# A change to a kernel

A Trainium2 kernel in Tile. Each change is traced through the code before it is run; then its result is given, and at the end why.

## The inputs

From the reference program:

~~~python
kernel_name = 'mk_conv_preact_d4_conv_nchw32_7c7f18'
~~~

The reference program's inputs, by name, type and shape:

~~~text
x: float32 [16, 32, 128, 128]
L0_conv_W2: float32 [128, 32]
L0_conv_b2: float32 [128]
L0_conv_W1: float32 [128, 32, 2]
L0_conv_b1: float32 [128]
L1_conv_weight: float32 [32, 32, 3, 3]
L2_conv_weights1: float32 [32, 32, 32, 32]
L3_conv_conv1_w: float32 [32, 160, 3, 3]
L3_conv_conv1_b: float32 [32]
L3_conv_conv2_w: float32 [32, 32, 3, 3]
L3_conv_conv2_b: float32 [32]
L3_conv_conv3_w: float32 [32, 32, 3, 3]
L3_conv_conv3_b: float32 [32]
L3_conv_conv4_w: float32 [32, 32, 3, 3]
L3_conv_conv4_b: float32 [32]
L3_conv_conv5_w: float32 [32, 32, 3, 3]
L3_conv_conv5_b: float32 [32]
L3_conv_conv6_w: float32 [32, 32, 3, 3]
L3_conv_conv6_b: float32 [32]
L3_conv_conv7_w: float32 [32, 32, 3, 3]
L3_conv_conv7_b: float32 [32]
L3_conv_deconv1_w: float32 [32, 32, 2, 2]
L3_conv_deconv1_b: float32 [32]
L3_conv_deconv2_w: float32 [32, 32, 2, 2]
L3_conv_deconv2_b: float32 [32]
L3_conv_deconv3_w: float32 [32, 32, 2, 2]
L3_conv_deconv3_b: float32 [32]
~~~

## The kernel

This version passes the check below. Parts that the changes do not touch are left out, as marked.

~~~python
import copy
from contextlib import ExitStack
import concourse.bass as bass
import concourse.tile as tile
from concourse import bass_isa, mybir
F32 = mybir.dt.float32
F16 = mybir.dt.float16
I32 = mybir.dt.int32
AF = mybir.ActivationFunctionType
ALU = mybir.AluOpType
AX = mybir.AxisListType
PSUM = bass.MemoryType.PSUM
B, C, H, W = 16, 32, 128, 128
HW = H * W
CHW = C * HW
NG = 4
M1 = 32
RND = 12582912.0
OPERATORS = (
    ((-1.0, -1.0, 0.0), (-1.0, 0.0, 1.0), (0.0, 1.0, 1.0)),
    ((-3.0, -5.0, 0.0), (-5.0, 0.0, 5.0), (0.0, 5.0, 3.0)),
    ((2.0, 0.0, 2.0), (0.0, -8.0, 0.0), (2.0, 0.0, 2.0)),
# ... lines 23 to 25 left out
GRAM_AT = {(0, 0): 204, (0, 1): 240, (1, 1): 276, (126, 126): 312, (126, 127): 348, (127, 127): 384}
GRAM = 420
def bc_view(t, g):
    return t.rearrange("b c h w -> (b c) (h w)")[g * 128 : (g + 1) * 128]
def bcast(ap, dim, n):
    dims = [list(x) for x in ap.ap]
    dims.insert(dim, [0, n])
    return bass.AP(ap.tensor, ap.offset, dims)
def inv_sqrt(nc, pool, v, n, eps):
    a = pool.tile([128, n], F32, name="is_a")
    nc.vector.tensor_scalar(a, v, eps, None, ALU.add)
    s = pool.tile([128, n], F32, name="is_s")
    nc.scalar.activation(s, a, AF.Sqrt)
    y = pool.tile([128, n], F32, name="is_y")
    nc.vector.reciprocal(y, s)
    t = pool.tile([128, n], F32, name="is_t")
# ... lines 42 to 46 left out
def norm_stats(nc, pool, ps, mv, n, avg, eps):
    mean = pool.tile([128, n], F32, name="ns_mean")
    nc.vector.tensor_copy(mean, mv[:, :, 0])
    p1 = ps.tile([128, 512], F32, name="acc")
    nc.tensor.matmul(p1[:, :n], avg, mean, start=True, stop=True)
    m = pool.tile([128, n], F32, name="ns_m")
    nc.vector.tensor_copy(m, p1[:, :n])
    d = pool.tile([128, n], F32, name="ns_d")
    nc.vector.tensor_sub(d, mean, m)
    nc.vector.tensor_mul(d, d, d)
    nc.vector.tensor_add(d, d, mv[:, :, 1])
    p2 = ps.tile([128, 512], F32, name="acc")
    nc.tensor.matmul(p2[:, :n], avg, d, start=True, stop=True)
    v = pool.tile([128, n], F32, name="ns_v")
    nc.vector.tensor_copy(v, p2[:, :n])
    return m, inv_sqrt(nc, pool, v, n, eps)
def kept_stats(nc, keep, pool, ps, mv, n, avg, eps, name):
    both = keep.tile([128, 2, n], F32, name=name)
    for i, v in enumerate(norm_stats(nc, pool, ps, mv, n, avg, eps)):
        nc.vector.tensor_copy(both[:, i], v)
    return both
def stage0(nc, tc, keep, cst, x, xs, w0, b1, b2, x1):
    T = 8
    NT = W // T
    F, I, G, O = range(4)
    KIND = {F: 1, I: 2, G: 3, O: 0}
    BANK = ((I, F), (O, G))
    with ExitStack() as ctx:
        sm = ctx.enter_context(tc.tile_pool(name="s0_sm", bufs=1))
        stat0 = sm.tile([128, NG, 32, 6], F32, name="stat0")
        mv = sm.tile([128, NG, 2], F32, name="mv0")
        with tc.tile_pool(name="s0_ld", bufs=4) as ld, tc.tile_pool(name="s0_ps", bufs=2, space=PSUM) as ps:
            for g in range(NG):
                for q in range(4):
                    t = ld.tile([128, 32 * W], F32, name="x_in")
                    nc.sync.dma_start(t, bc_view(x, g)[:, q * 32 * W : (q + 1) * 32 * W])
                    for k in range(8):
                        nc.vector.bn_stats(stat0[:, g, 8 * q + k, :], t[:, k * 512 : (k + 1) * 512])
                nc.vector.bn_aggr(mv[:, g, :], stat0[:, g].rearrange("p a b -> p (a b)"))
            m0, r0 = norm_stats(nc, sm, ps, mv, NG, cst["avg2_bc"], 1e-5)
        shift = sm.tile([128, NG], F32, name="shift0")
        nc.vector.scalar_tensor_tensor(shift, m0, -1.0, r0, ALU.mult, ALU.mult)
        wr = sm.tile([128, 3, 4, 32], F32, name="wr")
        for half in range(2):
            for n, kind in ((0, half), (1, 1 - half), (2, 2)):
                nc.sync.dma_start(
                    wr[64 * half : 64 * half + 64, n],
                    bass.AP(w0.tensor, w0.offset + 128 * kind, [[0, 2], [384, 32], [1, 128]]),
                )
        wb = sm.tile([128, 2, 4, 2, 32], F32, name="wb")
        wx = sm.tile([128, 4, 4, 32], F32, name="wx")
        for q in range(4):
            nc.vector.tensor_tensor(
                wx[:, q], bcast(wr[:, 2, KIND[q]], 1, 4), bcast(cst["m4_bc"], 2, 32), ALU.mult
            )
        for n in range(2):
            for q in range(4):
                nc.vector.tensor_tensor(wb[:, n, q], bcast(wr[:, n, q], 1, 2), bcast(cst["m2_b2"], 2, 32), ALU.mult)
        def weights(n, q):
            return wb[:, n, KIND[q]].rearrange("p b o -> p (b o)")
        bias1 = sm.tile([128, 4], F32, name="bias1")
        nc.sync.dma_start(bias1, b1)
        bias = sm.tile([128, 4], F32, name="bias2")
        nc.sync.dma_start(bias, b2)
        nc.vector.tensor_add(bias, bias, bias1)
        hs = [[sm.tile([128, T, 2, 2, H], F32, name=f"h_{c}_{i}") for i in range(2)] for c in range(2)]
        cs = [sm.tile([128, 2, H], F32, name=f"c_{c}") for c in range(2)]
        for c in range(2):
            nc.vector.memset(cs[c], 0.0)
            nc.gpsimd.memset(hs[c][1][:, T - 1], 0.0)
            for i in range(2):
                for pair in range(2):
                    nc.gpsimd.memset(hs[c][i][64 - 64 * pair : 128 - 64 * pair, :, pair, :, 0], 0.0)
        stat1 = sm.tile([128, NG, 32, 6], F32, name="stat1")
        xp = ctx.enter_context(tc.tile_pool(name="s0_x", bufs=2))
        rp = ctx.enter_context(tc.tile_pool(name="s0_r", bufs=2))
        gp = ctx.enter_context(tc.tile_pool(name="s0_g", bufs=2))
        with tc.tile_pool(name="s0_gps", bufs=2, space=PSUM) as gps:
            for ch in range(NT):
                t0 = T * ch
                n = min(t0 + T + 2, H)
                xn = xp.tile([128, NG, T, H], F32, name="xn")
                res = rp.tile([128, NG, T, H], F32, name="res")
                for g in range(NG):
                    nc.sync.dma_start(
                        xn[:, g].rearrange("p t h -> p (t h)"), bc_view(xs, g)[:, t0 * H : (t0 + T) * H]
                    )
                    v = xn[:, g, :, : t0 + T]
                    nc.scalar.activation(v, v, AF.Identity, bias=shift[:, g : g + 1], scale=r0[:, g : g + 1])
                    nc.sync.dma_start(
                        res[:, g].rearrange("p t h -> p (t h)"), bc_view(x, g)[:, t0 * H : (t0 + T) * H]
                    )
                for c in range(2):
                    new = n - t0 - 2
                    if ch:
                        for v in [hs[c][(ch - 1) % 2][:, T - 1, pair] for pair in range(2)] + [cs[c]]:
                            last = v[:, :, t0 + 1]
                            nc.gpsimd.tensor_copy(v[:, :, t0 + 2 : n], bcast(last, 2, new))
                for j in range(T):
                    t = t0 + j
                    for c in range(2):
                        h_in = hs[c][ch % 2][:, j - 1] if j else hs[c][(ch - 1) % 2][:, T - 1]
                        h_out, cell = hs[c][ch % 2][:, j], cs[c][:, :, :n]
                        pg = gps.tile([128, 2, 2, 2, H], F32, name=f"pg{c}")
                        place = {q: pg[:, i, k] for i, b in enumerate(BANK) for k, q in enumerate(b)}
                        for b in BANK:
                            for q in b:
                                nc.tensor.matmul(
                                    place[q][:, :, : t + 1],
                                    wx[:, q].rearrange("p b o -> p (b o)"),
                                    xn[:, 2 * c : 2 * c + 2, j, : t + 1],
                                    start=q == b[0],
                                    stop=False,
                                    skip_group_check=True,
                                )
                        for q in BANK[0] + BANK[1]:
                            for pair in range(2):
                                nc.tensor.matmul(
                                    place[q][64 * pair : 64 * pair + 64, :, :n],
                                    weights(pair, q),
                                    h_in[:, pair, :, :n],
                                    start=False,
                                    stop=True,
                                    skip_group_check=True,
                                )
                        gt = gp.tile([128, 4, 2, H], F32, name=f"gt{c}")
                        for q in (F, I, G, O):
                            nc.scalar.activation(
                                gt[:, q, :, :n],
                                place[q][:, :, :n],
                                AF.Tanh if q == G else AF.Sigmoid,
                                bias=bias[:, KIND[q] : KIND[q] + 1],
                            )
                        ig = gp.tile([128, 2, H], F32, name=f"ig{c}", bufs=1)
# ... lines 181 to 183 left out
                        th = gp.tile([128, 2, H], F32, name=f"th{c}")
                        nc.scalar.activation(th[:, :, :n], cell, AF.Tanh)
                        for pair in range(2):
                            own = slice(64 * pair, 64 * pair + 64)
                            other = slice(64 - 64 * pair, 128 - 64 * pair)
                            to = nc.gpsimd if pair else nc.vector
                            to.tensor_mul(
                                h_out[other, pair, :, 1:n], gt[own, O, :, : n - 1], th[own, :, : n - 1]
                            )
                            nc.vector.tensor_mul(h_out[own, pair, :, :n], gt[own, O, :, :n], th[own, :, :n])
                        for pair in range(2):
                            own = slice(64 * pair, 64 * pair + 64)
                            r = res[own, 2 * c : 2 * c + 2, j, :n]
                            nc.gpsimd.tensor_add(r, r, h_out[own, pair, :, :n])
                        if n < H:
                            r = res[:, 2 * c : 2 * c + 2, j, n:]
                            nc.gpsimd.tensor_add(r, r, bcast(h_out[:, 0, :, n - 1], 2, H - n))
                for g in range(NG):
                    flat = res[:, g].rearrange("p t h -> p (t h)")
                    for k in range(2):
                        nc.vector.bn_stats(stat1[:, g, 2 * ch + k, :], flat[:, k * 512 : (k + 1) * 512])
                    nc.sync.dma_start(bc_view(x1, g)[:, t0 * H : (t0 + T) * H], flat)
            for g in range(NG):
                nc.vector.bn_aggr(mv[:, g, :], stat1[:, g].rearrange("p a b -> p (a b)"))
        with tc.tile_pool(name="s0_ps2", bufs=2, space=PSUM) as ps:
            both = kept_stats(nc, keep, sm, ps, mv, NG, cst["avg2_bc"], 1e-5, "stats1")
            return both[:, 0], both[:, 1]
def jc_stats(nc, pool, ps, cst, v, n, name):
    rhs = pool.tile([128, n, 4], F32, name=f"{name}_r")
    nc.vector.tensor_tensor(rhs, bcast(v[:, :], 2, 4), bcast(cst["m4_bc"], 1, n), ALU.mult)
    p = ps.tile([128, 512], F32, name="acc")
    nc.tensor.matmul(p[:, : 4 * n], cst["sel_c"], rhs.rearrange("p g b -> p (g b)"), start=True, stop=True)
    out = pool.tile([128, 4 * n], F32, name=name)
    nc.vector.tensor_copy(out, p[:, : 4 * n])
    return out
def jc_rows(t, b, half, at=0, rows=16):
    first = t.offset + b * CHW + (64 * half + at) * W
    return bass.AP(t.tensor, first, [[16 * W, 4], [HW, C], [1, rows * W]])
class Weave:
    def __init__(self, work):
        self.work, self.pending = work, None
        self.now = self.base = self.credit = self.hold = self.dve = self.act = 0.0
        self.finished, self.count, self.put_off = -1, 0, []
    def later(self, us, step):
        self.count += 1
        v = self.base + us, self.count, step
        self.put_off.append(v)
        return v
    def done(self, v):
        if v in self.put_off:
            self.put_off.remove(v)
            v[2]()
    def due(self, now):
        while self.put_off and min(self.put_off)[0] <= now:
            v = min(self.put_off)
            self.put_off.remove(v)
            self.base = v[0]
            v[2]()
        self.base = self.now
    def step(self):
        v = self.pending or next(self.work, None)
        self.pending = None
        if v is None:
            return False
        if isinstance(v, tuple):
            if v[1] > self.finished:
                self.pending = v
                return False
        elif v < 0:
            self.hold = -v
# ... lines 254 to 257 left out
    def advance(self, pe):
        us = (self.dve + self.act) / 2 - self.now
        self.now += us
        self.credit = min(self.credit + us - pe, 4.0)
        self.hold = max(self.hold - us, 0.0)
        self.due(self.now)
        if self.credit < 1.0:
            return
        while self.credit > 0 and not self.hold and self.step():
            pass
def drain(*weaves):
    live = list(weaves)
    while live:
        w = min(live, key=lambda w: w.now)
        w.spent = 0.0
        go = w.step()
        w.now += w.spent + w.hold
        w.hold = 0.0
        w.due(w.now if go else float("inf"))
        if not go:
            live.remove(w)
def keep_order(nc, tc, start):
    last = {}
    for i in nc.cur_bb.bb.instructions[start:]:
        if i.engine in last:
            tc.add_manual_dep(
                i,
                last[i.engine].name,
                mybir.DependencyInfo(mybir.DependencyClass.NoSync, mybir.DependencyReason.DATA),
                reason="order",
            )
        last[i.engine] = i
DVE_US, ACT_US, PE_US = 2.28, 7.1, 0.87
def rest(nc, tc, cst, sel16, bias, m1, r1, a, d, out):
    with ExitStack() as ctx:
        sm = ctx.enter_context(tc.tile_pool(name="s1_sm", bufs=1))
        stat = sm.tile([128, B, 8, 6], F32, name="stat2")
        with tc.tile_pool(name="s1_ps0", bufs=2, space=PSUM) as ps:
            first = Differences(nc, sm, ps, cst, sel16, m1, r1, a["adder_w"], d, stat)
        bg = ctx.enter_context(tc.tile_pool(name="b_ps", bufs=4, space=PSUM))
        after = After(nc, tc, "left", sm, bg, cst, bias, a, d, stat, out)
        weave = after.weave = Weave(after.work(range(NG - 1)))
        start = len(nc.cur_bb.bb.instructions)
        with ExitStack() as front:
# ... lines 302 to 304 left out
        end.side, end.ps = "right", ctx.enter_context(tc.tile_pool(name="c_ps", bufs=4, space=PSUM))
        end.weave = Weave(end.work([NG - 1]))
        end.weave.now, end.weave.finished = weave.now, B - 1
        drain(weave, end.weave)
class Differences:
    R = 64
    P = W + 2
    def __init__(self, nc, sm, ps, cst, sel16, m1, r1, w, d, stat):
        self.nc, self.sel16, self.d, self.stat = nc, sel16, d, stat
        P = self.P
        r128 = jc_stats(nc, sm, ps, cst, r1, NG, "r128")
        shift = jc_stats(nc, sm, ps, cst, m1, NG, "shift")
        nc.vector.tensor_scalar(r128, r128, 128.0, None, ALU.mult)
        nc.vector.scalar_tensor_tensor(shift, shift, -1.0, r128, ALU.mult, ALU.mult)
        qw = sm.tile([128, 72], F32, name="qw")
        nc.sync.dma_start(qw, w)
        top = sm.tile([128, 1], F32, name="top")
        nc.vector.tensor_reduce(top, qw, AX.X, ALU.max, apply_absolute_value=True)
        alltop = sm.tile([128, 1], F32, name="alltop")
        nc.gpsimd.partition_all_reduce(alltop, top, 128, bass_isa.ReduceOp.max)
        scale = sm.tile([128, 1], F32, name="scale")
        nc.vector.tensor_scalar(scale, alltop, 1.0 / 127.0, 1e-8, ALU.mult, ALU.max)
        nc.vector.tensor_scalar(scale, scale, 2.0**0.5, None, ALU.mult)
        nc.vector.tensor_scalar(scale.bitcast(I32), scale.bitcast(I32), 0x7F800000, None, ALU.bitwise_and)
        nc.vector.reciprocal(scale, scale)
        nc.vector.tensor_scalar(qw, qw, scale, -127.0, ALU.mult, ALU.max)
        nc.vector.tensor_scalar(qw, qw, 127.0, RND, ALU.min, ALU.add)
        nc.vector.tensor_scalar(qw, qw, RND, None, ALU.subtract)
        neg = sm.tile([128, 72], F32, name="neg")
        nc.vector.tensor_scalar(neg, qw, -1.0, None, ALU.mult)
        taps = sm.tile([128, 8], F32, name="taps")
        nc.vector.tensor_reduce(taps, qw.rearrange("p (f t) -> p f t", t=9), AX.X, ALU.add)
        tapb = sm.tile([128, 8, 4], F32, name="tapb")
        nc.vector.tensor_tensor(tapb, bcast(taps[:, :], 2, 4), bcast(cst["m4_bc"], 1, 8), ALU.mult)
        sumw = sm.tile([128, 1], F32, name="sumw")
        p = ps.tile([128, 512], F32, name="acc")
# ... lines 341 to 348 left out
        nc.vector.tensor_scalar(sumw, p[:, :1], 2.0**-7, None, ALU.mult)
        self.r128, self.shift, self.qw, self.neg, self.sumw = r128, shift, qw, neg, sumw
        self.ring = [sm.tile([128, 8, P], F16, name=f"qt{i}") for i in range(2)]
        for t in self.ring:
            nc.gpsimd.memset(t, 0.0)
        q_d = d["q"]
        for row in (0, H + 1):
# ... lines 356 to 359 left out
    def unquantised(self, b, i):
        t = self.xp.tile([128, 8 * W], F32, name="xq")
        self.nc.sync.dma_start(t, jc_rows(self.d["x1"], b, i // 2, 8 * (i % 2), 8))
        return t
    def scaled(self, b, t):
        self.nc.scalar.activation(t, t, AF.Identity, bias=self.shift[:, b : b + 1], scale=self.r128[:, b : b + 1])
        self.weave.act += 1.1
    def quantise(self, b, i, t):
        nc, P, q_d = self.nc, self.P, self.d["q"]
        qt = self.ring[i % 2]
        v = t.rearrange("p (r w) -> p r w", w=W)
        nc.vector.tensor_scalar(qt[:, :, 1 : W + 1], v, RND, RND, ALU.add, ALU.subtract)
        flat = qt.rearrange("p r w -> p (r w)")
        nc.vector.tensor_scalar(flat, flat, -127.0, 127.0, ALU.max, ALU.min)
        first = q_d.offset + (b * C * (H + 2) + 64 * (i // 2) + 8 * (i % 2) + 1) * P
        to = bass.AP(q_d.tensor, first, [[16 * P, 4], [(H + 2) * P, C], [1, 8 * P]])
        self.weave.later(4.0, lambda: nc.sync.dma_start(to, flat))
        self.weave.dve += 1.1
    def loaded(self, b, half):
        P, q_d = self.P, self.d["q"]
        q = self.qp.tile([128, self.R + 2, P], F16, name="q")
        first = q_d.offset + (b * C * (H + 2) + self.R * half) * P
        self.nc.sync.dma_start(q, bass.AP(q_d.tensor, first, [[0, 4], [(H + 2) * P, C], [1, (self.R + 2) * P]]))
        return q
    def residual(self, b, half):
        xr = []
        for i in range(2):
            xr.append(self.rp.tile([128, 8 * W], F32, name="xr1"))
            self.nc.sync.dma_start(xr[i], jc_rows(self.d["x1"], b, half, 8 * i, 8))
        return xr
# ... lines 390 to 396 left out
        def store():
            for i in range(2):
                nc.sync.dma_start(jc_rows(self.d["x2"], b, half, 8 * i, 8), xr[i])
            if half:
                self.weave.finished = b
        self.weave.later(6.0, store)
        self.weave.dve += 5.6
    def sums(self, acc, d, i):
        c = 1 if i % 3 == 1 else 0
        for k in range(4):
            for j in range(4):
                row = 16 * j + 4 * k
                self.nc.tensor.matmul(
                    acc[k][32 * j : 32 * j + 32, :],
                    self.sel16[:, i // 9, :],
                    d[:, row : row + 4, c : c + W],
                    start=False,
                    stop=i == 71,
                )
    def linear(self, acc, q):
        for tap in range(9):
            kh, kw = tap // 3, tap % 3
            for j in range(4):
                for k in range(4):
                    rows = slice(32 * k, 32 * k + 32)
                    row = 16 * j + 4 * k + kh
                    self.nc.tensor.matmul(
# ... lines 424 to 426 left out
                        start=tap == 0,
                        stop=False,
                    )
    def run(self, tc, ctx, weave):
        nc, R, P = self.nc, self.R, self.P
        self.weave = weave
        self.xp = ctx.enter_context(tc.tile_pool(name="s1_x", bufs=2, side="right"))
        self.rp = ctx.enter_context(tc.tile_pool(name="s1_r", bufs=2, side="right"))
        self.qp = ctx.enter_context(tc.tile_pool(name="s1_q", bufs=2, side="right"))
        dp = ctx.enter_context(tc.tile_pool(name="s1_d", bufs=2, side="right"))
        ps = ctx.enter_context(tc.tile_pool(name="s1_ps", bufs=4, space=PSUM))
# ... lines 438 to 442 left out
        before, following = None, self.loaded(0, 0)
        for b in range(B):
            for half in range(2):
                q = following
                late, ahead, xq = [], [], {}
                for i in range(72):
                    if i == 3:
# ... lines 450 to 452 left out
                        acc = [ps.tile([128, 512], F32, name="acc1") for _ in range(4)]
                        self.linear(acc, q)
                        for t, n in ahead:
                            self.sums(acc, t, n)
                    if i == 8 and (b, half) != (B - 1, 1):
                        following = self.loaded(b + half, 1 - half)
                    if i == 40:
                        xr = self.residual(b, half)
                    if half == 0 and b + 1 < B:
                        k = (i - 6) // 15
                        if 0 <= k < 4 and (i - 6) % 15 == 0:
                            xq[k] = self.unquantised(b + 1, k)
                        k = (i - 16) // 15
                        if 0 <= k < 4 and (i - 16) % 15 == 0:
                            self.scaled(b + 1, xq[k])
                        k = (i - 22) // 15
                        if 0 <= k < 4 and (i - 22) % 15 == 0:
                            self.quantise(b + 1, k, xq[k])
                    tap = i % 9
                    kh, kw = tap // 3, tap % 3
                    act = weave.act + ACT_US < weave.dve + DVE_US and 3 <= i < 68 and len(late) < 2
                    t = dp.tile([128, R, P], F16, name="d_act" if act else "d_dve", bufs=2 if act else 3)
                    src = q[:, kh : kh + R, :] if kw == 1 else q[:, kh : kh + R, kw : kw + W]
# ... lines 476 to 480 left out
                    else:
                        nc.vector.tensor_scalar(dst, src, self.qw[:, i : i + 1], 0.0, ALU.subtract, ALU.max)
                        weave.dve += DVE_US
                        while late and (i - late[0][2] > 4 or i == 71):
                            self.sums(*late.pop(0))
                        if i < 3:
# ... lines 487 to 494 left out
def normalised(nc, pool, ps, weave, mv, n, avg, eps, out):
    mean = pool.tile([128, n], F32, name="ns_mean")
    nc.vector.tensor_copy(mean, mv[:, :, 0])
    yield -2.0
    p = ps.tile([128, 512], F32, name="acc")
# ... lines 500 to 502 left out
    v = pool.tile([128, n], F32, name="ns_v")
# ... lines 504 to 507 left out
    p = ps.tile([128, 512], F32, name="acc")
# ... lines 509 to 513 left out
def inv_sqrt_into(nc, pool, weave, out, v, n, eps):
    a = pool.tile([128, n], F32, name="is_a")
    nc.vector.tensor_scalar(a, v, eps, None, ALU.add)
    i = pool.tile([128, n], I32, name="is_i")
    nc.vector.tensor_scalar(i, a.bitcast(I32), 1, None, ALU.arith_shift_right)
    nc.vector.tensor_scalar(i, i, -1.0, 1597463007.0, ALU.mult, ALU.add)
    y, t = i.bitcast(F32), pool.tile([128, n], F32, name="is_t")
# ... lines 521 to 526 left out
def replicated(nc, pool, src, n, name):
    wr = pool.tile([128, n, 32], F32, name=name)
    nc.sync.dma_start(wr, bass.AP(src.tensor, src.offset, [[0, 4], [n * 32, 32], [1, n * 32]]))
    return wr
MEET = {(0, 0): ((0, 1),), (0, 1): ((1, 0), (2, 1)), (1, 0): ((0, 0), (1, 1)), (1, 1): ((2, 0),)}
class Composed:
    def __init__(self, nc, sm, wts, deconv, conv, bd, bias, store):
        self.nc, self.bd, self.b3, self.store = nc, bd, bias, store
        self.names = deconv, conv
        self.wts = wts
        self.bias = sm.tile([128, 1], F32, name=f"b_{conv}")
    def compose(self, pool, ps):
# ... lines 539 to 541 left out
        p = ps.tile([128, 512], F32, name="acc")
# ... lines 543 to 562 left out
        t = pool.tile([128, 25, 32], F32, name="co_t")
# ... lines 564 to 573 left out
        p = ps.tile([128, 512], F32, name="acc")
# ... lines 575 to 578 left out
    def loaded(self, pool):
        u = copy.copy(self)
        u.t = pool.tile([128, 25, 32], F32, name=f"u_{self.names[1]}")
        self.nc.sync.dma_start(u.t.rearrange("p t o -> p (t o)"), self.store)
        return u
    def round(self, src, n, acc, pick):
        nc, t = self.nc, self.t
        for tap in range(4):
            for j in range(4):
                par, row, rows, o = pick(j)
                top, left = row + par // 2 + tap // 2, par % 2 + tap % 2
                for blk in range(4):
                    part = slice(32 * blk, 32 * blk + 32)
                    nc.tensor.matmul(
                        acc[blk][32 * j : 32 * j + 32, o : o + rows * n],
# ... lines 594 to 596 left out
                        stop=tap == 3,
                        skip_group_check=True,
                    )
            yield rows * n / 512 * 0.2 + 0.95
            if tap != 2:
                continue
            for j in range(4):
                par, row, rows, o = pick(j)
                pr, pc = par // 2, par % 2
                col = o + pc * (n - 1)
                parts = [(2 + pc, slice(col, (rows - 1) * n + col + 1, n), rows)]
                if row == 0 and pr == 0:
                    parts += [(0, slice(o, o + n), n), (4 + pc, slice(col, col + 1), 1)]
                if row + rows == n and pr == 1:
                    at = (rows - 1) * n
                    parts += [(1, slice(o + at, o + at + n), n), (6 + pc, slice(at + col, at + col + 1), 1)]
                for k, to, width in parts:
                    for blk in range(4):
                        part = slice(32 * blk, 32 * blk + 32)
                        b = self.bd[part]
                        nc.tensor.matmul(
                            acc[blk][32 * j : 32 * j + 32, to],
                            t[part, 16 + k, :],
                            bass.AP(b.tensor, b.offset, [list(b.ap[0]), [0, width]]),
                            start=False,
                            stop=False,
                            skip_group_check=True,
                        )
            yield 0.4
PARTS = {"all": ((0, 1, 2), (0, 1, 2), 0, 0, 5, 5, 1.0)}
# ... lines 627 to 636 left out
class After:
    def __init__(self, nc, tc, side, sm, ps, cst, bias, a, d, stat, out):
        self.nc, self.tc, self.side, self.ps, self.cst, self.bias = nc, tc, side, ps, cst, bias
        self.a, self.d, self.stat, self.out = a, d, stat, out
        store = [d["up"][i] for i in range(3)]
        self.up5 = Composed(nc, sm, a, "deconv1", "conv5", bias[:, 7:8], bias[:, 4:5], store[0])
        self.up6 = Composed(nc, sm, a, "deconv2", "conv6", bias[:, 8:9], bias[:, 5:6], store[1])
        self.up7 = Composed(nc, sm, a, "deconv3", "conv7", bias[:, 9:10], bias[:, 6:7], store[2])
    def pool(self, name, bufs=1):
        return self.tc.tile_pool(name=name, bufs=bufs, side=self.side)
    def work(self, groups):
        if 0 in groups:
            yield from self.prepare()
        for g in groups:
            with self.pool("g_sm") as sm:
                yield ("after", 4 * g + 3)
                yield -8.0
                self.stats3 = sm.tile([128, 2, 1], F32, name="stats3")
                yield from self.forward(g)
                with ExitStack() as kept:
                    yield from self.encoder(g, kept)
                    yield from self.last(g)
    def acc(self):
        return self.ps.tile([128, 512], F32, name="acc")
    def prepare(self):
# ... lines 662 to 665 left out
        with self.pool("f_sm") as pool:
            w1 = replicated(nc, pool, self.a["conv1"], 45, "w1")
            yield -20.0
            for k, op in enumerate(OPERATORS):
                t = pool.tile([128, 90, 32], F32, name="fold", bufs=2)
                nc.vector.memset(t, 0.0)
                src = w1[:, 9 * k : 9 * k + 9, :].rearrange("p (h w) o -> p h (w o)", w=3)
                for n, (th, tw, r0, c0, h, w, sign) in PARTS.items():
                    at, const = PART_AT[n]
                    v = t[:, at : at + h * w, :].rearrange("p (h w) o -> p h (w o)", w=w)
                    for ur in range(3):
                        for uc in range(3):
                            rows = [i for i in th if 0 <= i + ur - r0 < h]
                            cols = [i for i in tw if 0 <= i + uc - c0 < w]
                            if not op[ur][uc] or not rows or not cols:
                                continue
                            r, c = rows[0] + ur - r0, cols[0] + uc - c0
                            dst = v[:, r : r + len(rows), 32 * c : 32 * (c + len(cols))]
                            s = src[:, rows[0] : rows[-1] + 1, 32 * cols[0] : 32 * (cols[-1] + 1)]
# ... lines 685 to 694 left out
    def forward(self, g):
        nc, tc, cst, d, weave = self.nc, self.tc, self.cst, self.d, self.weave
        x2, xm_d, z_d = d["x2"], d["xm"], d["z"]
        with self.pool("t_m") as mp:
            mr = mp.tile([128, 2, 4, C], F32, name="mr")
            xs = mp.tile([128, 8, 16, 32], F32, name="xs")
            nc.gpsimd.memset(xs[:64, 4:], 0.0)
            nc.gpsimd.memset(xs[64:, :4], 0.0)
            with self.pool("t_t") as tp, ExitStack() as rows:
                xp = rows.enter_context(self.pool("t_x", 4))
                def load(n):
                    xh = xp.tile([128, 16, W], F32, name="xh")
                    first = x2.offset + (4 * g + n // 2) * CHW + 16 * (n % 2) * HW
                    nc.sync.dma_start(xh, bass.AP(x2.tensor, first, [[W, H], [HW, 16], [1, W]]))
                    return xh
                xh = [load(n) for n in range(4)]
                mv = tp.tile([128, 4, 2], F32, name="mv2")
                for i in range(4):
                    nc.vector.bn_aggr(mv[:, i, :], self.stat[:, 4 * g + i].rearrange("p a b -> p (a b)"))
                both = tp.tile([128, 2, 4], F32, name="both2")
                yield from normalised(nc, tp, self.ps, weave, mv, 4, cst["avg8_jc"], 1e-5, both)
                diag = tp.tile([32, 8, C], F32, name="diag")
# ... lines 717 to 724 left out
                def centred(n):
                    x, cs = xh[n], slice(16 * (n % 2), 16 * (n % 2) + 16)
                    nc.vector.tensor_tensor(x, x, bcast(mr[:, 0, n // 2, cs], 2, W), ALU.subtract)
                    weave.dve += 2.2
                def scaled(n, p):
                    cs = slice(16 * (n % 2), 16 * (n % 2) + 16)
                    t1 = tp.tile([128, 16, M1], F32, name="t1", bufs=2)
                    nc.vector.tensor_tensor(
                        t1, p.rearrange("p (c k) -> p c k", k=M1), bcast(mr[:, 1, n // 2, cs], 2, M1), ALU.mult
                    )
                    weave.dve += 0.7
                    t1s[n] = t1
                def second(n):
# ... lines 738 to 741 left out
                    def out():
                        xm = tp.tile([128, 4, M1], F32, name="xm", bufs=2)
                        nc.vector.tensor_copy(xm.rearrange("p q k -> p (q k)"), p[:, :128])
                        weave.dve += 0.3
                        first = xm_d.offset + (4 * g + n // 2) * 32768 + 16384 * (n % 2)
                        to = bass.AP(xm_d.tensor, first, [[32, 128], [4096, 4], [1, 32]])
                        weave.later(2.0, lambda: nc.sync.dma_start(to, xm))
                        if n % 2:
                            weave.later(6.0, lambda: self.modes(g, n // 2, tp, xs))
# ... lines 751 to 778 left out
    def modes(self, g, b, pool, xs):
        nc, weave, xm_d = self.nc, self.weave, self.d["xm"]
        xw = pool.tile([128, 16, 32], F32, name="xw", bufs=2)
        first = xm_d.offset + (4 * g + b) * 32768
        for half in range(2):
# ... lines 784 to 801 left out
    def weights(self, pool, i):
        w = pool.tile([128, 4, 16, C], F32, name="mix")
        self.nc.sync.dma_start(w, self.a["mix"][i])
        return w
    def mixing(self, g, xs, wp, wt):
# ... lines 807 to 824 left out
        zs = wp.tile([128, 2, 4, 4, 32], F32, name="zs", bufs=1)
        for half in range(2):
# ... lines 827 to 831 left out
        for half in range(2):
# ... lines 833 to 837 left out
    def back(self, g, load):
        nc, tc, cst, d, weave = self.nc, self.tc, self.cst, self.d, self.weave
        x2, x3, z_d = d["x2"], d["x3"], d["z"]
        with self.pool("t_z") as zp_, self.pool("t_r", 4) as rp:
            def rows(n):
                first = g * 4 * CHW + (4 * (n // 2) + 64 * (n % 2)) * W
                return lambda t: bass.AP(t.tensor, t.offset + first, [[HW, 128], [32 * W, 2], [1, 4 * W]])
            def residual(n):
                xr.append(rp.tile([128, 2, 4 * W], F32, name="xr2"))
                nc.sync.dma_start(xr[n], rows(n)(x2))
            xr = []
            stat = zp_.tile([128, 32, 6], F32, name="stat3")
            zi = zp_.tile([128, 32, 32], F32, name="zi")
# ... lines 851 to 858 left out
            o1 = zp_.tile([128, 32, 4, 32], F32, name="o1")
# ... lines 860 to 881 left out
            def take_out(n, pf):
                if n > 3:
                    weave.done(ready[n])
                for r in range(2):
                    v = xr[n][:, r]
                    nc.vector.scalar_tensor_tensor(v, pf[r], 2.0**-15, v, ALU.mult, ALU.add)
                for r in range(2):
                    nc.vector.bn_stats(stat[:, 2 * n + r, :], xr[n][:, r])
                weave.dve += 2.8
                weave.later(4.0, lambda: nc.sync.dma_start(rows(n)(x3), xr[n]))
                if n < 12:
                    ready[n + 4] = weave.later(10.0, lambda: residual(n + 4))
# ... lines 894 to 915 left out
            mv = zp_.tile([128, 1, 2], F32, name="mv3")
            nc.vector.bn_aggr(mv[:, 0, :], stat.rearrange("p a b -> p (a b)"))
            yield from normalised(nc, zp_, self.ps, weave, mv, 1, cst["avg2_bc"], 1e-5, self.stats3)
    def frames(self, g, pool):
        nc, x3, weave = self.nc, self.d["x3"], self.weave
        shift = []
        ring = [pool.tile([128, 20, W + 4], F32, name=f"xp{i}") for i in range(2)]
# ... lines 923 to 925 left out
        def parts(ch, half):
            lo, hi = max(16 * ch - 2 + 10 * half, 0), min(16 * ch + 8 + 10 * half, H)
            off = lo - (16 * ch - 2)
            return ring[ch % 2], lo, hi, ring[ch % 2][:, off : off + hi - lo, 2 : W + 2]
        def load(ch, half):
            t, lo, hi, v = parts(ch, half)
            nc.sync.dma_start(v, bc_view(x3, g).rearrange("p (h w) -> p h w", w=W)[:, lo:hi, :])
        def normalise(ch, half, us):
            t, lo, hi, v = parts(ch, half)
            def step():
                if not shift:
                    shift.append(pool.tile([128, 1], F32, name="fr_shift"))
# ... lines 938 to 952 left out
    def statistics(self, g, pool, frames, sides, out, tables):
        nc, cst, weave = self.nc, self.cst, self.weave
        load, normalise, chunk = frames
        ready = {(n // 2, n % 2): normalise(n // 2, n % 2, 0.5 + 4.0 * n) for n in range(4)}
        gm = [pool.tile([128, GRAM], F32, name="gm", bufs=2) for _ in range(2)]
        for k in range(2):
            nc.sync.dma_start(gm[k], self.a["gram"][:, k])
        f = pool.tile([128, 24], F32, name="es_f")
        ends = (slice(2, 4), slice(W, W + 2))
        yield -14.0
        gram = [self.acc() for _ in range(4)]
        def products(xp, l, rows, width, at, start, stop):
            n = (width + 4) * (rows.stop - rows.start)
            for j in range(0, W, width):
# ... lines 967 to 1006 left out
                def following(ch=ch, half=half):
                    load((ch + 2) % 8, half)
                    if ch + 2 < H // 16:
                        ready[ch + 2, half] = normalise(ch + 2, half, 18.0)
# ... lines 1011 to 1016 left out
        red = pool.tile([128, 5, 5], F32, name="es_red")
        t = pool.tile([128, 5, 24], F32, name="es_t")
        nc.vector.tensor_tensor(t, bcast(f[:, :], 1, 5), cst["edge_mean"].rearrange("p (k f) -> p k f", k=5), ALU.mult)
        nc.vector.tensor_reduce(red[:, 4, :], t, AX.X, ALU.add)
        for k in range(5):
            for blk in range(4):
                w = pool.tile([128, GRAM], F32, name="es_w", bufs=2)
# ... lines 1024 to 1027 left out
            if k < 3:
                gm[k % 2] = pool.tile([128, GRAM], F32, name="gm", bufs=2)
# ... lines 1030 to 1036 left out
        own = pool.tile([128, 4, 5], F32, name="es_own")
        sq = pool.tile([128, 5], F32, name="es_sq")
        nc.vector.tensor_tensor(own, p[:, :20].rearrange("p (b k) -> p b k", k=5), bcast(cst["m4_bc"], 2, 5), ALU.mult)
        nc.vector.tensor_reduce(sq, own.rearrange("p b k -> p k b"), AX.X, ALU.add)
        mean = pool.tile([128, 5], F32, name="es_mean")
        nc.vector.tensor_scalar(mean, q[:, :5], 1.0 / HW, None, ALU.mult)
        var = pool.tile([128, 5], F32, name="es_var")
# ... lines 1044 to 1047 left out
    def encoder(self, g, kept):
        nc, tc, cst, weave, bias = self.nc, self.tc, self.cst, self.weave, self.bias
        y2 = self.padded(kept.enter_context(self.pool("e_y2")), 32, "y2")
        with self.pool("e_in") as xp:
            frames = self.frames(g, xp)
            yield from self.back(g, frames[0])
            with self.pool("e_f") as fp:
                yield from self.first_layers(g, fp, frames, y2)
        rp = kept.enter_context(self.pool("e_y6"))
        with self.pool("e_c") as cp:
            yield from self.small_layers(cp, rp, None, y2)
    def first_layers(self, g, fp, frames, y2):
        nc, tc, weave = self.nc, self.tc, self.weave
        sides = fp.tile([128, H + 4, 4], F32, name="sides")
        ops = fp.tile([128, 2, 5], F32, name="ops")
        wf = fp.tile([128, 90, 32], F32, name="wf")
        b1 = fp.tile([128, 4], F32, name="b1")
        with self.pool("e_v", 3) as pool:
            v = []
            def table():
                k, half = len(v) // 2, len(v) % 2
                v.append(pool.tile([128, 45, 32], F32, name="v"))
                nc.sync.dma_start(
                    v[-1].rearrange("p t o -> p (t o)"), self.d["fold"][k, :, 1440 * half : 1440 * half + 1440]
                )
# ... lines 1073 to 1095 left out
        nc, tc, weave, bias = self.nc, self.tc, self.weave, self.bias
# ... lines 1097 to 1128 left out
        def pool_into(dst, n, b):
            def evict(r, rows, acc, blk):
                top, half = 1 + r // 2, rows // 2
                self.spread(
                    lambda part, j: dst[part, top + half * j : top + half * j + half, 1 : 1 + n // 2],
                    self.pooled(cp, acc, rows, n),
                    blk,
                    bias[:, b : b + 1],
                    nc.vector,
                )
            return evict
        def flat(r, rows, acc, blk):
            self.spread(
                lambda part, j: y4[part, 1 + r + rows * j : 1 + r + rows * j + rows, 1:17],
                acc.rearrange("p (r w) -> p r w", w=16),
                blk,
                bias[:, 3:4],
                nc.vector,
            )
# ... lines 1148 to 1173 left out
    def padded(self, pool, n, name):
        nc, t = self.nc, pool.tile([128, n + 2, n + 2], F32, name=name)
        nc.vector.memset(t[:, 0, :], 0.0)
        nc.vector.memset(t[:, n + 1, :], 0.0)
        nc.vector.memset(t[:, :, 0], 0.0)
        nc.vector.memset(t[:, :, n + 1], 0.0)
        self.weave.dve += 0.5
        return t
    def pooled(self, pool, a, rows, n):
        t = pool.tile([128, 128], F32, name="pooled", bufs=4)
        v = t[:, : rows * n // 4]
        src = a.rearrange("p (r a w b) -> p r w a b", a=2, b=2, w=n // 2)
        self.nc.vector.tensor_reduce(v, src, AX.XY, ALU.max)
        self.weave.dve += 0.65
        return v.rearrange("p (r w) -> p r w", w=n // 2)
    def spread(self, dst, src, blk, b, engine):
        nc, weave = self.nc, self.weave
        for j in range(4):
            d, s = dst(slice(32 * blk, 32 * blk + 32), j), src[32 * j : 32 * j + 32]
            bj = b[32 * j : 32 * j + 32]
            if engine is nc.vector:
                nc.vector.tensor_scalar(d, s, bj, None, ALU.add)
                weave.dve += 0.3
            else:
                nc.scalar.activation(d, s, AF.Identity, bias=bj)
                weave.act += 0.45
    def conv1(self, g, pool, frames, y1, sides, wf, b1):
        nc, tc, cst, weave, R = self.nc, self.tc, self.cst, self.weave, 16
        def tap_of(n, i):
            at, const = PART_AT[n]
            size = PARTS[n][4] * PARTS[n][5]
            return wf[:, const if i == size else at + i, :]
# ... lines 1206 to 1233 left out
        cut = pool.tile([128, 4, 2, 8, 4], F32, name="cut")
# ... lines 1235 to 1288 left out
            def spread(top=1 + R // 2 * ch, out=out):
                for blk in range(4):
                    self.spread(
                        lambda part, j: y1[part, top + 2 * j : top + 2 * j + 2, 1:65],
                        out[blk],
                        blk,
                        b1[:, blk : blk + 1],
                        nc.scalar,
                    )
# ... lines 1298 to 1302 left out
    def last(self, g):
        nc, tc, cst, weave = self.nc, self.tc, self.cst, self.weave
        with self.pool("l_y") as yp, self.pool("l_x", 2) as xp:
            y6 = self.y6
            up = self.up7.loaded(yp)
            def at(t, unit, j):
                first = t.offset + g * 4 * CHW + (32 * unit + 8 * j) * W
                return bass.AP(t.tensor, first, [[HW, 32], [CHW, 4], [1, 8 * W]])
            def load(unit):
                xr = xp.tile([128, 4, 8 * W], F32, name="xr3")
                for j in range(4):
                    nc.sync.dma_start(xr[32 * j : 32 * j + 32], at(self.d["x3"], unit, j))
                return xr
            xr = [load(0), load(1)]
            rhs = yp.tile([128, 2, 4], F32, name="l_rhs")
            nc.vector.tensor_tensor(rhs, bcast(self.stats3[:, :, 0], 2, 4), bcast(cst["m4_bc"], 1, 2), ALU.mult)
# ... lines 1319 to 1322 left out
            ms = yp.tile([128, 8], F32, name="l_ms")
            nc.vector.tensor_copy(ms, p[:, :8])
            mean, istd = ms[:, 0:4], ms[:, 4:8]
            one = yp.tile([128, 4], F32, name="l_one")
            nc.vector.tensor_scalar(one, istd, up.bias, 1.0, ALU.mult, ALU.add)
            yield -4.0
            def multiply(x, s, pr, blk):
                for pc in range(2):
                    v = x[:, blk].rearrange("p (r a w b) -> p r a w b", a=2, b=2, w=64)[:, :, pr, :, pc]
                    nc.vector.scalar_tensor_tensor(v, v, mean[:, blk : blk + 1], s[:, pc], ALU.subtract, ALU.mult)
                weave.dve += 1.0
            def done(x, unit):
                for blk in range(4):
                    nc.scalar.activation(x[:, blk], x[:, blk], AF.Identity, bias=mean[:, blk : blk + 1])
                weave.act += 4.4
                weave.later(14.0, lambda: store(x, unit))
            def store(x, unit):
                for j in range(4):
                    nc.sync.dma_start(at(self.out, unit, j), x[32 * j : 32 * j + 32])
                if unit < 2:
                    ready[unit] = weave.later(10.0, lambda: reload(unit))
            def reload(unit):
                xr[unit] = load(unit + 2)
            ready = [None, None]
            for unit in range(4):
                weave.done(ready[unit % 2])
                x = xr[unit % 2]
                for pr in range(2):
# ... lines 1351 to 1354 left out
                    for blk in range(4):
                        s = yp.tile([128, 2, 4, 64], F32, name="s", bufs=3)
# ... lines 1357 to 1372 left out
def reflections():
    import numpy as np
    s = np.zeros((3, H, H))
    for d in range(3):
        for p in range(H):
            q = p + d - 1
            s[d, p, -q if q < 0 else 2 * H - 2 - q if q >= H else q] += 1
    return s
def edge_mean():
    import numpy as np
    d = reflections().sum(1)[:, [0, 1, H - 2, H - 1]] - 1.0
    out = np.zeros((5, 24))
    for k, op in enumerate(OPERATORS):
        for i in range(3):
            for j in range(3):
                out[k, 0:4] += op[i][j] * d[i]
                out[k, 4:8] += op[i][j] * d[j]
                out[k, 8:] += op[i][j] * np.outer(d[i], d[j]).ravel()
    return out.astype(np.float32)
# ... lines 1392 to 1394 left out
    both = np.einsum("apr,bpq->abrq", s, s)
    out = np.zeros((128, 5, GRAM))
    def fill(k, m, width, at):
        for w in range(W):
            for q in range(width + 4):
                c = w // width * width - 2 + q
                if 0 <= c < W:
                    out[w, k, at + q] = m[w, c]
    for k, op in enumerate(OPERATORS):
        o = np.array(op)
        for r, r2, width, at in [(64, 64 + a, 64, 68 * a) for a in range(3)] + [(*v, 32, n) for v, n in GRAM_AT.items()]:
# ... lines 1406 to 1408 left out
def constants():
    import numpy as np
    p = np.arange(128)
    same = lambda a: (a[:, None] == a[None, :]).astype(np.float32)
# ... lines 1413 to 1415 left out
    parts = {
# ... lines 1417 to 1425 left out
        "edge_mean": np.tile(edge_mean().reshape(1, -1), (128, 1)),
        "cas": cas,
        "cas_t": np.tile(cas.T, (4, 1)),
    }
    at, n = {}, 0
    for name, a in parts.items():
        at[name] = (n, n + a.shape[1])
# ... lines 1433 to 1438 left out
def layout(v):
# ... lines 1440 to 1448 left out
    for i in (1, 2):
        a[f"b{i}"] = np.tile(v[f"L0_conv_b{i}"].reshape(4, C).T, (4, 1))
# ... lines 1451 to 1453 left out
    both = np.stack([modes, modes[:, :, neg][:, :, :, neg]]).reshape(2, C, C, 2, 16, 8, 4)
# ... lines 1455 to 1462 left out
    a["bias"] = np.stack([np.tile(v[f"L3_conv_{n}_b"], 4) for n in convs + deconvs], 1)
# ... lines 1464 to 1466 left out
def program(nc, tc, a, at, out):
    def scratch(name, *shape):
        return nc.dram_tensor(name, shape, F32, kind="Internal").ap()
    d = {f"x{i}": scratch(f"x{i}_d", B, C, H, W) for i in (1, 2, 3)}
    d["q"] = nc.dram_tensor("q_d", (B, C, H + 2, W + 2), F16, kind="Internal").ap()
# ... lines 1472 to 1475 left out
    with tc.tile_pool(name="keep", bufs=1) as keep:
        cw = keep.tile(list(a["consts"].shape), F32, name="cw")
        nc.scalar.dma_start(cw, a["consts"])
        cst = {n: cw[:, lo:hi] for n, (lo, hi) in at.items()}
        sel16 = keep.tile([128, 9, 32], F16, name="sel16")
        nc.scalar.dma_start(sel16, a["sel16"])
        bias = keep.tile([128, 10], F32, name="bias")
# ... lines 1483 to 1485 left out
def kernel(**inputs):
    import concourse.bacc as bacc
    from concourse.bass_utils import run_bass_kernel_spmd
    arrays, at = layout(inputs)
# ... lines 1490 to 1492 left out
    for n, t in arrays.items():
        a[n[3:-5]] = nc.dram_tensor(n, t.shape, mybir.dt.from_np(t.dtype), kind="ExternalInput").ap()
    out = nc.dram_tensor("out_0_dram", (B, C, H, W), F32, kind="ExternalOutput").ap()
# ... lines 1496 to 1500 left out
~~~

## The check

Each version is built for the chip and then run in the instruction-level simulator with its race detector on. The run must end, and the outputs must be finite and agree with the reference within bounds. A version can fail by a data race, a semaphore race, a deadlock, NaN or inf, wrong values, a read of memory that it has not written, or a refusal by the build. The simulator fills memory that was never written with NaN and refuses most reads of bytes that still belong to an earlier tile. Tile gives a tile its slot at its first write; tiles of one tag take their slots in the order in which the code first writes them, while other ready work may be reordered; a deadlock over slots is found when the kernel is built.

## Change 1, to the kernel above

~~~diff
--- before.py
+++ after.py
@@ -84,8 +84,13 @@
                         nc.vector.bn_stats(stat0[:, g, 8 * q + k, :], t[:, k * 512 : (k + 1) * 512])
                 nc.vector.bn_aggr(mv[:, g, :], stat0[:, g].rearrange("p a b -> p (a b)"))
             m0, r0 = norm_stats(nc, sm, ps, mv, NG, cst["avg2_bc"], 1e-5)
-        shift = sm.tile([128, NG], F32, name="shift0")
-        nc.vector.scalar_tensor_tensor(shift, m0, -1.0, r0, ALU.mult, ALU.mult)
+        norm = sm.tile([128, 2, NG], F32, name="norm0")
+        nc.vector.tensor_copy(norm[:, 0], r0)
+        nc.vector.scalar_tensor_tensor(norm[:, 1], m0, -1.0, r0, ALU.mult, ALU.mult)
+        swapped = sm.tile([128, 2, NG], F32, name="norm1")
+        nc.vector.tensor_copy(swapped[:64], norm[64:])
+        nc.vector.tensor_copy(swapped[64:], norm[:64])
+        norm = (norm, swapped)
         wr = sm.tile([128, 3, 4, 32], F32, name="wr")
         for half in range(2):
             for n, kind in ((0, half), (1, 1 - half), (2, 2)):
@@ -93,13 +98,8 @@
                     wr[64 * half : 64 * half + 64, n],
                     bass.AP(w0.tensor, w0.offset + 128 * kind, [[0, 2], [384, 32], [1, 128]]),
                 )
-        wb = sm.tile([128, 2, 4, 2, 32], F32, name="wb")
-        wx = sm.tile([128, 4, 4, 32], F32, name="wx")
-        for q in range(4):
-            nc.vector.tensor_tensor(
-                wx[:, q], bcast(wr[:, 2, KIND[q]], 1, 4), bcast(cst["m4_bc"], 2, 32), ALU.mult
-            )
-        for n in range(2):
+        wb = sm.tile([128, 3, 4, 2, 32], F32, name="wb")
+        for n in range(3):
             for q in range(4):
                 nc.vector.tensor_tensor(wb[:, n, q], bcast(wr[:, n, q], 1, 2), bcast(cst["m2_b2"], 2, 32), ALU.mult)
         def weights(n, q):
@@ -128,11 +128,17 @@
                 xn = xp.tile([128, NG, T, H], F32, name="xn")
                 res = rp.tile([128, NG, T, H], F32, name="res")
                 for g in range(NG):
-                    nc.sync.dma_start(
-                        xn[:, g].rearrange("p t h -> p (t h)"), bc_view(xs, g)[:, t0 * H : (t0 + T) * H]
+                    rows = bc_view(xs, g)[:, t0 * H : (t0 + T) * H]
+                    for half in range(2):
+                        own = half ^ g % 2
+                        nc.sync.dma_start(
+                            xn[64 * half : 64 * half + 64, g].rearrange("p t h -> p (t h)"),
+                            rows[64 * own : 64 * own + 64],
+                        )
+                    v = xn[:, g, :, : t0 + T]
+                    nc.scalar.activation(
+                        v, v, AF.Identity, bias=norm[g % 2][:, 1, g : g + 1], scale=norm[g % 2][:, 0, g : g + 1]
                     )
-                    v = xn[:, g, :, : t0 + T]
-                    nc.scalar.activation(v, v, AF.Identity, bias=shift[:, g : g + 1], scale=r0[:, g : g + 1])
                     nc.sync.dma_start(
                         res[:, g].rearrange("p t h -> p (t h)"), bc_view(x, g)[:, t0 * H : (t0 + T) * H]
                     )
@@ -149,16 +155,20 @@
                         h_out, cell = hs[c][ch % 2][:, j], cs[c][:, :, :n]
                         pg = gps.tile([128, 2, 2, 2, H], F32, name=f"pg{c}")
                         place = {q: pg[:, i, k] for i, b in enumerate(BANK) for k, q in enumerate(b)}
-                        for b in BANK:
-                            for q in b:
-                                nc.tensor.matmul(
-                                    place[q][:, :, : t + 1],
-                                    wx[:, q].rearrange("p b o -> p (b o)"),
-                                    xn[:, 2 * c : 2 * c + 2, j, : t + 1],
-                                    start=q == b[0],
-                                    stop=False,
-                                    skip_group_check=True,
-                                )
+                        for e in range(2):
+                            for k in range(2):
+                                for i in range(2):
+                                    q = BANK[i][k]
+                                    for pair in range(2):
+                                        half = slice(64 * (pair ^ e ^ i), 64 * (pair ^ e ^ i) + 64)
+                                        nc.tensor.matmul(
+                                            place[q][64 * pair : 64 * pair + 64, e ^ i, : t + 1],
+                                            weights(2, q)[half],
+                                            xn[half, 2 * c + (e ^ i), j, : t + 1],
+                                            start=k == 0 and e == 0,
+                                            stop=False,
+                                            skip_group_check=True,
+                                        )
                         for q in BANK[0] + BANK[1]:
                             for pair in range(2):
                                 nc.tensor.matmul(
~~~

### Trace

1. The diff, hunk by hunk.
- Hunk 1: `shift` is replaced by `norm0` [128,2,4] (scale `r0`, shift) and by `norm1`, a copy with the partition halves swapped.
- Hunk 2: `wx` is removed. `wb` grows to [128,3,4,2,32], and n=2 is masked with `m2_b2`.
- Hunk 3: `xn[:, g]` is loaded by two DMAs of 64 partitions, with halves swapped for odd g. The activation takes `norm[g % 2]`.
- Hunk 4: the four K=128, M=128 input matmuls into `pg{c}` become 16 matmuls with K=64 and M=64, selected by `half`. `start` is `k == 0 and e == 0`.

2. Hunk 1. `norm[:, 0]` and `norm[:, 1]` are both written before the two copies read `norm`. `swapped[:64]` and `swapped[64:]` together cover all 128 partitions. Each copy has one SBUF input, so the hang rule for two inputs starting in different quadrants does not apply. The starts are 0 and 64. The tags `norm0` and `norm1` are distinct in a `bufs=1` pool. The activation's bias and scale are [128,1] fp32 slices starting at partition 0, like `v`.

3. Hunk 2, weight contents. The `wr` DMA source `[[0, 2], [384, 32], [1, 128]]` puts channel `p % 32` on partition p. For n=2, both halves hold kind 2. `weights(2, q)` is `wb[:, 2, KIND[q]]`, shape [128, 64] with columns (b o), so `KIND` is applied once, as it was in `wx`. The definition of `m2_b2` is left out. Its use in the recurrent matmul, whose K=128 rows map to 64 output columns (b o), fits a mask on `(p // 32) % 2`, which is the same in both halves. The loop `n in range(3)` writes every slice before any matmul reads it. `wb` takes 3072 bytes per partition, against 2048 + 2048 for the old `wb` and `wx`, so the space falls.

4. Hunk 3. `half ^ g % 2` parses as `half ^ (g % 2)`. For g=0, half 0 takes rows 0-63 and half 1 takes rows 64-127. For g=1, half 0 takes rows 64-127 and half 1 takes rows 0-63. `norm[1]` is `swapped`, whose partitions 0-63 hold the statistics of partitions 64-127, which matches. Both DMAs precede the activation that reads `xn[:, g, :, : t0 + T]`, and together they write the whole slice.

5. Hunk 4, data mapping. Let s = e ^ i. The output is partitions `64*pair`, slot s, and the group is g = 2c + s, so g % 2 = s. The `xn` half is pair ^ s, which holds source half (pair ^ s) ^ s = pair. That is the batch pair that the old block-diagonal `wx` sent to those output partitions. For each q, i and k are fixed, e covers both slots and pair covers both halves. Coverage is complete, with columns `: t + 1` as before. lhsT and rhs both start at `half`, and the output starts at 0 or 64, so the tile positions are consistent.

6. Banks. `pg` holds 2·2·2·128 fp32 = 4096 bytes per partition, which is two banks. `pg[:, i]` is 512 fp32, so bank i holds both gates of `BANK[i]` and both slots. The code's order for one step, as (e,k,i,pair): bank, row tile, output partitions, column offset (k·256 + s·128):
- 0,0,0,0: bank 0, rows 0-63, partitions 0-63, column 0, start.
- 0,0,0,1: bank 0, rows 64-127, partitions 64-127, column 0, start.
- 0,0,1,0: bank 1, rows 64-127, partitions 0-63, column 128, start.
- 0,0,1,1: bank 1, rows 0-63, partitions 64-127, column 128, start.
- 0,1,·,·: the same rows and partitions, columns 256 and 384, no start.
- 1,0,0,0: bank 0, rows 64-127, partitions 0-63, column 128.
- 1,0,0,1: bank 0, rows 0-63, partitions 64-127, column 128.
- 1,0,1,0: bank 1, rows 0-63, partitions 0-63, column 0.
- 1,0,1,1: bank 1, rows 64-127, partitions 64-127, column 0.
- 1,1,·,·: likewise, columns 384 and 256.

7. Are the written-bits right? The Trainium skill, "PSUM — Partial Sum Buffer", states that a starting matmul clears the bits of the whole bank on the quadrants it writes. Here each bank × half gets exactly one start, and that start is the first write there. Later writes use disjoint columns, find clear bits and overwrite. The recurrent matmuls over `:n` add on columns up to t and overwrite beyond, and every column that the gate activations read in `:n` is written. At t=0 one column is written and n=10. At t=60, 61 columns are written and n=66. At t=127, 128 columns are written and n=128. On values alone the change is correct.

8. Can two row tiles write one bank at the same time? The old matmuls used all 128 rows, so there was a single row tile. Now matmuls 0,0,0,0 and 0,0,0,1 are adjacent on TensorE, use row tiles 0 and 64, and both write bank 0 of the same tile `pg`. The Trainium skill, "TensorE: Matmul & The Clock Gate", states that matmuls start and end in program order, but that matmuls on distinct row groups run concurrently, a few nanoseconds apart. Program order therefore does not keep their writes apart. The PSUM page quotes the vendor: column tiles may share a bank on disjoint partitions, but different row tiles may not access one bank at the same time, and software must synchronise them. Its measured collision is for the same bank × quadrant. This adjacent pair differs in quadrant, so it breaks the bank-level rule but not the measured one.

9. Does the same bank × quadrant case also arise? Bank 0, partitions 0-63 is written by 0,1,0,0 from rows 0-63 and then by 1,0,0,0 from rows 64-127, four matmuls later in the code. The three matmuls between them are small, with N = t + 1, which is 1 at t=0. The loop order, with `e` outermost, spaces the pair out but adds no wait. Tile gives two TensorE instructions queue order only, and the safe form of one PSUM tile per row tile is not used: one `pg` takes all 16. No line in the hunk adds a semaphore or drain. `skip_group_check=True` names the accumulation-group check, not ordering. The same holds for bank 1, from 0,1,1,0 (rows 64-127) to 1,0,1,0 (rows 0-63). The case recurs at every j and c, beginning at ch=0, j=0, c=0.

10. Remaining places. The `gps` pool keeps two tags × two bufs × two banks = 8 banks, so slots are unchanged. The removal of `shift` and `wx` drops only dependencies of their own readers, which are rewritten. Lines 181 to 183 are left out and are not touched by the diff.

11. Weighing. The data mapping, bits, space and operands all close (steps 2 to 7). What stays open is PSUM access: writes from different row tiles enter one bank, in the code back to back across quadrants and four apart within one quadrant pair, with only queue order between them. This occurs on every schedule, in the first recurrence step. The forecast is a data race in the form of a PSUM bank conflict. A pass follows only if the detector judges by quadrant and treats the spaced pair as ordered.

Verdict before the run: it fails with a data race (chance of passing: 35 in 100).

### Result

The version failed with a data race.

~~~text
PsumBankConflict: PSUM bank conflict (core 0): PE WRITE(pg0_346) and the earlier PE WRITE(pg0_346) both use PSUM bank 0, partitions 0-31, and nothing orders them: the earlier instruction is PE instruction #5 and engine PE is only synchronized with PE instructions through #2. PSUM collision: two Tensor Engine matmuls from different row tiles (stationary operands at SBUF partitions 0 and 64, tiling mode 64x64) write the same PSUM bank quadrant (partitions 0-63 and 0-63) without ordering. The PE array runs different row tiles of one tiling mode concurrently; on trn2 this is NRT error 1004 (PSUM_COLLISION) at 4 or more fp32 columns per matmul and silently wrong sums at 1-2 columns.
Prior Instruction I-351 :  PE Matmult out=[dt.float32@pg0_346_set+256:[[1024, 64], [1, 1]]] in=[dt.float32@xn_328_set:[[4096, 64], [1, 1]], dt.float32@wb_279_set+576:[[768, 64], [1, 64]]] start_tensor_calc=False stop_tensor_calc=False tile_size=(64, 64) tile_position=(0, 0) 
Current Instruction I-355 :  PE Matmult out=[dt.float32@pg0_346_set+128:[[1024, 64], [1, 1]]] in=[dt.float32@xn_328_set+263168:[[4096, 64], [1, 1]], dt.float32@wb_279_set+49792:[[768, 64], [1, 64]]] start_tensor_calc=False stop_tensor_calc=False tile_size=(64, 64) tile_position=(64, 0) 
~~~

## Trying a fix

Step 9 found this: I-351 is its write 0,1,0,0 (row tile 0, offset 256) and I-355 its 1,0,0,0 (row tile 64, offset 128), both in bank 0. The row tile is `pair ^ e ^ i`; making the bank `e ^ i` gives each bank half one row tile.

~~~diff
--- before.py
+++ after.py
@@ -155,5 +155,5 @@
                         h_out, cell = hs[c][ch % 2][:, j], cs[c][:, :, :n]
                         pg = gps.tile([128, 2, 2, 2, H], F32, name=f"pg{c}")
-                        place = {q: pg[:, i, k] for i, b in enumerate(BANK) for k, q in enumerate(b)}
+                        place = {q: pg[:, :, i, k] for i, b in enumerate(BANK) for k, q in enumerate(b)}
                         for e in range(2):
                             for k in range(2):
@@ -172,12 +172,13 @@
                         for q in BANK[0] + BANK[1]:
                             for pair in range(2):
-                                nc.tensor.matmul(
-                                    place[q][64 * pair : 64 * pair + 64, :, :n],
-                                    weights(pair, q),
-                                    h_in[:, pair, :, :n],
-                                    start=False,
-                                    stop=True,
-                                    skip_group_check=True,
-                                )
+                                for s in range(2):
+                                    nc.tensor.matmul(
+                                        place[q][64 * pair : 64 * pair + 64, s, :n],
+                                        weights(pair, q),
+                                        h_in[:, pair, s, :n],
+                                        start=False,
+                                        stop=True,
+                                        skip_group_check=True,
+                                    )
                         gt = gp.tile([128, 4, 2, H], F32, name=f"gt{c}")
                         for q in (F, I, G, O):
~~~

Bank s, half `pair` now takes input writes only from row tile `pair ^ s`, and still exactly one start, its first write. Recurrent matmuls split by slot stay in one bank, 16 instead of 8 per step; `pg` keeps two banks. New risks: each gate activation reads two banks, and the K=128 matmuls follow K=64 ones in the same quadrant. `sums` after `linear` is a passing precedent for such a mode change. Chance of passing: 84 in 100.

The patched version passed the check.

The run confirms the layout by slot: no bank × quadrant takes input writes from both row tiles, which cures the fault. It was not run on a chip. The patch gives up the recurrent matmuls over both slots, now 16 for each `c` and `j`, and an overlap: every gate activation reads both banks, so none can start while `O` and `G` matmuls still write one. The forecast's precedent of `linear` rests partly on left-out lines 424 to 426.

## Why change 1 failed

The Trainium skill, "PSUM — Partial Sum Buffer", gives the rule that decides: matmuls from different row tiles of one tiling mode must not write one bank × quadrant unordered. Before the change, the `wx` matmuls used all 128 rows, a single row tile.

A chip is exposed too: that page measures wrong sums at 1-2 columns and error 1004 from 4 columns. Whether these two, four matmuls apart in the code's order, overlap there was not run.

The trace in hindsight. Step 9 decided it, with the columns and row tiles that step 6 lists.

The result settles step 11's doubt: the detector does not treat the spaced pair as ordered, and it raised nothing for the adjacent pair in different quadrants.

What step 8 describes, adjacent `pair` 0 and 1 from different row tiles in one bank on different quadrants, remains in the patched version. The check accepts it. The PSUM page's vendor quote forbids it at bank level, while its measured collision is per quadrant; on a chip, not run.

Step 3 inferred the left-out `m2_b2` from its use; the patched version keeps `weights(2, q)[half]` and its values agree with the reference.

To carry over. When a change splits a K=128 matmul into row tiles, list bank, output quadrants and stationary start partition for every matmul, and check that, among matmuls of one tiling mode, each bank × quadrant is written from one row tile only, unless a wait or an explicit drain separates the writers. Spacing in issue order is not a wait.
